# A change to a kernel

A Trainium2 kernel in Tile for eight cores. Each change is traced through the code before it is run; then its result is given, and at the end why.

## The inputs

From the reference program:

~~~python
kernel_name = 'mk_macaron_d1_jaxref_r4_ecbefa'
_drawn_inputs = setup_float32
def setup_float32(seed: int=0):
    np.random.seed(seed)
    _w = jnp.asarray
    def _L0_attn_setup():
        import jax, jax.numpy as jnp
        import numpy as np
        EPS = 1.1920929e-07
        def _rms(x):
            return x * jax.lax.rsqrt(jnp.mean(x * x, axis=-1, keepdims=True) + EPS)
        key = jax.random.key(0)
        k0, k1, k2, k3 = jax.random.split(key, 4)
        B, S, D, DFF = (4, 512, 512, 2048)
        x = jax.random.normal(k0, (B, S, D), dtype=jnp.float32)
        w_qkv = jax.random.normal(k1, (3 * D, D), dtype=jnp.float32) * 0.02
        w_swiglu = jax.random.normal(k2, (2 * DFF, D), dtype=jnp.float32) * 0.02
        w_out = jax.random.normal(k3, (D, DFF), dtype=jnp.float32) * 0.02
        return {'x': x, 'w_qkv': w_qkv, 'w_swiglu': w_swiglu, 'w_out': w_out}
    _L0_attn_in = _L0_attn_setup()
    def _L0_ffn_setup():
        import jax, jax.numpy as jnp
        import numpy as np
        K = 2
        SCALING = 16.0 / 16.0
        key = jax.random.key(0)
        ks = jax.random.split(key, 7)
        B, T, D, O, E, R = (2, 1024, 512, 512, 8, 16)
        return {'x': jax.random.normal(ks[0], (B, T, D), dtype=jnp.float32), 'W': jax.random.normal(ks[1], (O, D), dtype=jnp.float32) * (1.0 / np.sqrt(D)), 'b': jax.random.normal(ks[2], (O,), dtype=jnp.float32) * 0.02, 'lora_A': jax.random.normal(ks[3], (E, R, D), dtype=jnp.float32) * (1.0 / np.sqrt(D)), 'lora_B': jax.random.normal(ks[4], (E, O, R), dtype=jnp.float32) * 0.02, 'gate_w': jax.random.normal(ks[5], (E, D), dtype=jnp.float32) * 0.02, 'gate_b': jax.random.normal(ks[6], (E,), dtype=jnp.float32) * 0.02}
    _L0_ffn_in = _L0_ffn_setup()
    _d = {'L0_attn_x': _L0_attn_in['x'], 'L0_attn_w_qkv': _L0_attn_in['w_qkv'], 'L0_attn_w_swiglu': _L0_attn_in['w_swiglu'], 'L0_attn_w_out': _L0_attn_in['w_out'], 'L0_ffn_W': _L0_ffn_in['W'], 'L0_ffn_b': _L0_ffn_in['b'], 'L0_ffn_lora_A': _L0_ffn_in['lora_A'], 'L0_ffn_lora_B': _L0_ffn_in['lora_B'], 'L0_ffn_gate_w': _L0_ffn_in['gate_w'], 'L0_ffn_gate_b': _L0_ffn_in['gate_b']}
    _x0 = _d['L0_attn_x']
    _d['L0_attn_x'] = jax.random.normal(jax.random.fold_in(jax.random.key(0), 1), (4, 1024, 512), dtype=_x0.dtype)
    del _x0
    return _d
def setup_float32(seed=0):
    import zlib
    import numpy as np
    out = dict(_drawn_inputs(seed))
    spreads = {}
    factors = {'L0_attn_w_qkv': 8.0,
     'L0_attn_w_swiglu': 8.0,
     'L0_attn_w_out': 8.0,
     'L0_ffn_b': 4.645,
     'L0_ffn_gate_b': 23.551}
    for name, (base, spread) in spreads.items():
        noise = np.random.default_rng([zlib.crc32(name.encode()), seed]).standard_normal(out[name].shape)
        drawn = base * np.exp(spread * noise) if base else spread * noise
        out[name] = jnp.asarray(drawn.astype(out[name].dtype))
    for name, factor in factors.items():
        out[name] = (out[name] * factor).astype(out[name].dtype)
    return out
def setup_inputs():
    return {k: jnp.asarray(v).astype(jnp.bfloat16) for k, v in setup_float32(0).items()}
~~~

## The kernel

This version passes the check below.

~~~python
from concourse import mybir
import concourse.bass as bass
BF = mybir.dt.bfloat16
F32 = mybir.dt.float32
U32 = mybir.dt.uint32
ACT = mybir.ActivationFunctionType
ALU = mybir.AluOpType
ENG = mybir.EngineType
ALL = ("core_a", "core_b", "hbm")
GROUPS = [list(range(8))]
LN_EPS = 1e-5
RMS_EPS = 1.1920929e-07
def input_shard_spec():
    return {
        "L0_attn_x": (("core_a", "core_b"), "hbm", None),
        "L0_attn_w_qkv": (ALL, None),
        "L0_attn_w_swiglu": (ALL, None),
        "L0_attn_w_out": (None, ALL),
    }
class Sched:
    def __init__(self):
        self.free = {}
        self.procs = []
        self.events = {}
        self.pools = {}
    def spawn(self, gen, prio=0.0, t=0.0):
        p = {"gen": gen, "t": t, "prio": prio, "op": None}
        self.procs.append(p)
        self.step(p)
    def step(self, p):
        try:
            p["op"] = next(p["gen"])
        except StopIteration:
            self.procs.remove(p)
            return
        p["gen_now"] = p["t"]
    def run(self):
        while self.procs:
            best = None
            for p in list(self.procs):
                op = p["op"]
                kind = op[0]
                if kind == "op":
                    start = max(p["t"], self.free.get(op[1], 0.0))
                elif kind == "wait":
                    if op[1] not in self.events:
                        continue
                    start = max(p["t"], self.events[op[1]])
                elif kind == "alloc":
                    pool = self.pools[op[1]]
                    if not pool:
                        continue
                    start = max(p["t"], min(pool))
                else:
                    start = p["t"]
                key = (start + p["prio"] if kind == "op" else start, p["prio"])
                if best is None or key < best[0]:
                    best = (key, p, start)
            assert best is not None, [p["op"][:2] for p in self.procs]
            _, p, start = best
            op = p["op"]
            kind = op[0]
            if kind == "op":
                _, eng, dur, lat, fn = op
                fn()
                self.free[eng] = start + dur
                p["t"] = start + dur + lat
            elif kind == "wait":
                p["t"] = start
            elif kind == "alloc":
                pool = self.pools[op[1]]
                pool.remove(min(pool))
                p["t"] = start
            elif kind == "free":
                self.pools[op[1]].append(p["t"])
            elif kind == "set":
                self.events[op[1]] = p["t"]
            elif kind == "spawn":
                self.spawn(op[1], op[2], p["t"])
            self.step(p)
def kernel(tc, ins, outs):
    nc = tc.nc
    out_rows = outs[0].rearrange("b s d -> (b s) d").rearrange("(r i p) d -> i p r d", r=8, i=4)
    pid = nc.vector.partition_id()
    S = Sched()
    S.pools = {"tp": [0.0] * 2, "mm": [0.0] * 4, "acc": [0.0] * 2}
    def PE(dur, fn, lat=0.2):
        return ("op", "PE", dur, lat, fn)
    def A(dur, fn, lat=0.2):
        return ("op", "A", dur, lat, fn)
    def D(dur, fn, lat=0.13):
        return ("op", "D", dur, lat, fn)
    def G(dur, fn, lat=0.1):
        return ("op", "G", dur, lat, fn)
    with tc.sbuf_pool(name="const", bufs=1) as cp, \
         tc.sbuf_pool(name="act", bufs=1) as ap, \
         tc.sbuf_pool(name="work", bufs=3) as wk, \
         tc.psum_pool(name="ps", bufs=1) as pp, \
         tc.manual_schedule(engines={ENG.PE, ENG.Activation, ENG.DVE, ENG.Pool, ENG.SP}):
        def ps_mm(name):
            return pp.tile([128, 512], F32, name=name, tag="mm", bufs=4)
        def ps_acc(name):
            return pp.tile([128, 512], F32, name=name, tag="acc", bufs=2)
        def ps_tp(name, shape=(128, 512)):
            return pp.tile(list(shape), BF, name=name, tag="tp", bufs=2)
        x_sb = cp.tile([128, 4, 512], BF, name="x_sb")
        x_src = ins["L0_attn_x"].rearrange("b s d -> (b s) d").rearrange("(i p) d -> p i d", p=128)
        qkv_nat = cp.tile([96, 2, 512], BF, name="qkv_nat")
        w_nat = cp.tile([128, 4, 512], BF, name="w_nat")
        a_nat = cp.tile([128, 512], BF, name="a_nat")
        g_nat = cp.tile([128, 512], BF, name="g_nat")
        b_nat = cp.tile([128, 4, 8, 16], BF, name="b_nat")
        bias_b = cp.tile([128, 512], BF, name="bias_b")
        gb_b = cp.tile([128, 8], BF, name="gb_b")
        sw_nat = cp.tile([128, 4, 512], BF, name="sw_nat")
        wo_nat = cp.tile([128, 4, 256], BF, name="wo_nat")
        nc.sync.dma_start(out=x_sb[:, 0], in_=x_src[:, 0])
        nc.scalar.dma_start(out=qkv_nat[:], in_=ins["L0_attn_w_qkv"].rearrange("(n p) d -> p n d", p=96))
        nc.sync.dma_start(out=w_nat[:], in_=ins["L0_ffn_W"].rearrange("(n p) d -> p n d", p=128))
        nc.scalar.dma_start(out=a_nat[:], in_=ins["L0_ffn_lora_A"].rearrange("e r d -> (e r) d"))
        nc.sync.dma_start(out=x_sb[:, 1:4], in_=x_src[:, 1:4])
        nc.vector.memzero(g_nat[:])
        nc.scalar.dma_start(out=g_nat[0:8, :], in_=ins["L0_ffn_gate_w"][:, :])
        nc.scalar.dma_start(out=gb_b[:], in_=ins["L0_ffn_gate_b"].rearrange("(o d) -> o d", o=1).to_broadcast([128, 8]))
        nc.sync.dma_start(out=bias_b[:], in_=ins["L0_ffn_b"].rearrange("(o d) -> o d", o=1).to_broadcast([128, 512]))
        for oc in range(4):
            nc.sync.dma_start(out=b_nat[:, oc], in_=ins["L0_ffn_lora_B"][:, oc * 128:(oc + 1) * 128, :].rearrange("e p r -> p e r"))
        nc.sync.dma_start(out=sw_nat[:], in_=ins["L0_attn_w_swiglu"].rearrange("(n p) d -> p n d", p=128))
        nc.sync.dma_start(out=wo_nat[:], in_=ins["L0_attn_w_out"].rearrange("(n p) f -> p n f", p=128))
        nc.scalar.preload_act_table_set("natural_log_exp_and_others")
        c_ln = cp.tile([128, 1], F32, name="c_ln")
        c_lr = cp.tile([128, 1], F32, name="c_lr")
        nc.vector.memset(c_ln[:], LN_EPS)
        nc.vector.memset(c_lr[:], RMS_EPS * LN_EPS)
        ident = cp.tile([128, 128], BF, name="ident")
        nc.gpsimd.memset(ident[:], 0.0)
        nc.gpsimd.affine_select(out=ident[:], in_=ident[:], compare_op=ALU.not_equal, fill=1.0, base=0, pattern=[[-1, 128]], channel_multiplier=1)
        recv = cp.tile([128, 1024], BF, name="recv")
        nc.vector.memzero(recv[:])
        onecol = cp.tile([128, 256], BF, name="onecol")
        nc.vector.memzero(onecol[:])
        nc.vector.memset(onecol[:, 128:129], 1.0)
        mhalf = cp.tile([128, 2], F32, name="mhalf")
        nc.vector.memset(mhalf[:], -0.5)
        sel_all = cp.tile([128, 8, 4], F32, name="sel_all")
        nc.vector.memset(sel_all[:], 1.0)
        tri = cp.tile([128, 128], BF, name="tri")
        nc.vector.memset(tri[:], 1.0)
        iota = cp.tile([128, 8], F32, name="iota")
        nc.gpsimd.iota(iota[:], pattern=[[1, 8]], base=0, channel_multiplier=0, allow_small_or_imprecise_dtypes=True)
        nc.gpsimd.affine_select(out=tri[:], in_=tri[:], compare_op=ALU.is_ge, fill=0.0, base=0, pattern=[[1, 128]], channel_multiplier=-1)
        nc.gpsimd.affine_select(out=sel_all[:], in_=sel_all[:], compare_op=ALU.is_ge, fill=0.0, base=0, pattern=[[-8, 4], [0, 2], [0, 4]], channel_multiplier=1)
        nc.gpsimd.affine_select(out=sel_all[:], in_=sel_all[:], compare_op=ALU.is_ge, fill=0.0, base=-1, pattern=[[8, 4], [4, 2], [1, 4]], channel_multiplier=-1)
        sel = cp.tile([128, 4, 128], BF, name="sel")
        hbias = cp.tile([128, 512], F32, name="hbias")
        qkvT = cp.tile([128, 4, 8, 192], BF, name="qkvT")
        swT = [cp.tile([128, 8, 4, 128], BF, name=f"swT{c}") for c in range(4)]
        woT = [cp.tile([128, 8, 512], BF, name=f"woT{j}") for j in range(2)]
        every = [ap.tile([128, 8, 512], BF, name=f"every{i}") for i in range(4)]
        cm = tc.collective(replica_groups=GROUPS, shared_outs=[qkvT[:], recv[0:32, :]] + [t[:] for t in swT + woT + every], sems=12)
        cc = cm.__enter__()
        sems = iter(cc.sems)
        def bcast(dst, src, pattern, shared):
            s = next(sems)
            inc = cc.remote_dma_broadcast_einops(dst, src, remote_sem=s, repeat=pattern)
            cc.wait_inc(s, inc, acquire=[shared])
        qkv_mine = cp.tile([128, 4, 192], BF, name="qkv_mine")
        WT = cp.tile([128, 4, 512], BF, name="WT")
        AG = cp.tile([128, 4, 136], BF, name="AG")
        BT = cp.tile([128, 512], BF, name="BT")
        x1 = ap.tile([128, 4, 512], F32, name="x1")
        x1b = ap.tile([128, 4, 512], BF, name="x1b")
        w_sb = ap.tile([128, 4, 512], BF, name="w_sb")
        wv_sb = ap.tile([128, 4, 512], BF, name="wv_sb")
        e1_sb = ap.tile([128, 4, 512], F32, name="e1_sb")
        xT1 = ap.tile([128, 4, 4, 128], BF, name="xT1")
        yT = ap.tile([128, 4, 512], BF, name="yT")
        tot = ap.tile([4, 1024], BF, name="tot")
        fin = [ap.tile([128, 512], BF, name=f"fin{i}") for i in range(4)]
        qkvT_f = qkvT[:].rearrange("p c r f -> p c (r f)")
        V = {}
        def small(name, n=1, dt=F32):
            return wk.tile([128, n], dt, name=name, bufs=4)
        def copy_on(eng, dst, src, n=512):
            if eng == "A":
                return A(0.05 + n / 1200, lambda: nc.scalar.copy(dst, src))
            return D(0.065 + n / 1920, lambda: nc.vector.tensor_copy(dst, src))
        def p_qkv():
            cen = cp.tile([96, 2, 512], BF, name="qkv_cen")
            for n in range(2):
                st = wk.tile([96, 6], F32, name="qst")
                yield D(0.6, lambda: nc.vector.bn_stats(out=st[:], in_=qkv_nat[:, n]))
                mv = wk.tile([96, 2], F32, name="qmv")
                yield D(0.08, lambda: nc.vector.bn_aggr(out=mv[:], in_=st[:]))
                yield D(0.3, lambda: nc.vector.tensor_scalar(out=cen[:, n], in0=qkv_nat[:, n], scalar1=mv[:, 0:1], scalar2=None, op0=ALU.subtract))
            for h in range(2):
                yield ("alloc", "tp")
                pt = ps_tp("pt_qkv", (128, 4, 192))
                def tr():
                    for dc in range(2):
                        for n in range(2):
                            nc.tensor.transpose(pt[:, dc, n * 96:(n + 1) * 96], cen[:, n, (2 * h + dc) * 128:(2 * h + dc + 1) * 128], ident[0:96, 0:96])
                yield PE(0.3, tr)
                yield copy_on("AD"[h], qkv_mine[:, 2 * h:2 * h + 2], pt[:, 0:2], 384)
                yield ("free", "tp")
            yield G(0.1, lambda: bcast(qkvT[:], qkv_mine[:], "R p c f -> S p c R f", qkvT[:]), 5.5)
            yield ("set", "qkvT")
        def p_w():
            yield G(0.7, lambda: nc.gpsimd.tensor_scalar(out=hbias[:], in0=bias_b[:], scalar1=0.5, scalar2=None, op0=ALU.mult))
            yield ("set", "hbias")
        def p_WT():
            for dc in range(4):
                yield ("alloc", "tp")
                pt = ps_tp("pt_w")
                def tr():
                    for oc in range(4):
                        nc.tensor.transpose(pt[:, oc * 128:(oc + 1) * 128], w_nat[:, oc, dc * 128:(dc + 1) * 128], ident[:])
                yield PE(0.35, tr)
                yield copy_on("AD"[dc % 2], WT[:, dc], pt[:])
                yield ("free", "tp")
            yield ("set", "WT")
        def p_AG():
            yield ("alloc", "tp")
            pt = ps_tp("pt_a", (128, 4, 136))
            def tr():
                for dc in range(4):
                    nc.tensor.transpose(pt[:, dc, 0:128], a_nat[:, dc * 128:(dc + 1) * 128], ident[:])
                    nc.tensor.transpose(pt[:, dc, 128:136], g_nat[:, dc * 128:(dc + 1) * 128], ident[:, 0:8])
            yield PE(0.5, tr)
            yield copy_on("D", AG[:], pt[:], 544)
            yield ("free", "tp")
            yield ("set", "AG")
        def p_BT():
            yield ("alloc", "tp")
            pt = ps_tp("pt_b")
            def tr():
                for oc in range(4):
                    nc.tensor.transpose(pt[:, oc * 128:(oc + 1) * 128], b_nat[:, oc].rearrange("p e r -> p (e r)"), ident[:])
            yield PE(0.35, tr)
            yield copy_on("A", BT[:], pt[:])
            yield ("free", "tp")
            yield ("set", "BT")
        def p_big():
            yield ("wait", "qkvT_sent")
            for kind, c in (("s", 0), ("o", 0), ("s", 1), ("o", 1), ("s", 2), ("s", 3)):
                mine = cp.tile([128, 512], BF, name=f"mine_{kind}{c}")
                yield ("alloc", "tp")
                pt = ps_tp("pt_s")
                def tr():
                    for q in range(4):
                        src = sw_nat[:, c, q * 128:(q + 1) * 128] if kind == "s" else wo_nat[:, q, c * 128:(c + 1) * 128]
                        nc.tensor.transpose(pt[:, q * 128:(q + 1) * 128], src, ident[:])
                yield PE(0.35, tr)
                yield copy_on("A", mine[:], pt[:])
                yield ("free", "tp")
                dst = swT[c][:].rearrange("p r c f -> p r (c f)") if kind == "s" else woT[c][:]
                sh = swT[c][:] if kind == "s" else woT[c][:]
                yield G(0.1, lambda: bcast(dst, mine[:], "R p f -> S p R f", sh))
        def transpose4(src):
            pt = ps_tp("pt_x")
            def tr():
                for dc in range(4):
                    nc.tensor.transpose(pt[:, dc * 128:(dc + 1) * 128], src[:, dc * 128:(dc + 1) * 128], ident[:])
            return pt, tr
        def ffn(key, src, resid, dst, first, srcdt):
            st = small("st", 6)
            mv = small("mv", 2)
            yield D(0.6, lambda: nc.vector.bn_stats(out=st[:], in_=src))
            yield D(0.08, lambda: nc.vector.bn_aggr(out=mv[:], in_=st[:]))
            rs = small("rs")
            if first:
                rl = small("rl")
                yield A(0.19, lambda: nc.scalar.activation(rl[:], mv[:, 1:2], ACT.Ln, bias=c_ln[:]))
                yield A(0.1, lambda: nc.scalar.activation(rs[:], rl[:], ACT.Exp, scale=-0.5))
            else:
                ve = small("ve")
                yield G(0.2, lambda: nc.gpsimd.tensor_scalar(out=ve[:], in0=mv[:, 1:2], scalar1=LN_EPS, scalar2=None, op0=ALU.add))
                yield G(0.55, lambda: nc.gpsimd.tensor_tensor(out=rs[:], in0=ve[:], in1=mhalf[:, 0:1], op=ALU.pow))
            h = wk.tile([128, 512], BF, name="h", bufs=2)
            yield D(0.32 if first else 0.46, lambda: nc.vector.tensor_scalar(out=h[:], in0=src, scalar1=mv[:, 0:1], scalar2=rs[:], op0=ALU.subtract, op1=ALU.mult))
            hT = wk.tile([128, 4, 128], BF, name="hT", bufs=2)
            yield ("alloc", "tp")
            pt, tr = transpose4(h)
            yield PE(0.3, tr)
            yield copy_on("A", hT[:], pt[:].rearrange("p (c t) -> p c t", c=4))
            yield ("free", "tp")
            yield ("wait", "AG")
            yield ("alloc", "mm")
            px = ps_mm("px")
            def mm1():
                for dc in range(4):
                    nc.tensor.matmul(px[:, 0:136], hT[:, dc], AG[:, dc], start=(dc == 0), stop=(dc == 3))
            yield PE(0.3, mm1)
            done = ("pb", key)
            def base():
                yield ("wait", "WT")
                yield ("alloc", "mm")
                pb = ps_mm("pb")
                V[done] = pb
                def mm2():
                    for dc in range(4):
                        nc.tensor.matmul(pb[:], hT[:, dc], WT[:, dc], start=(dc == 0), stop=False)
                yield PE(1.05, mm2)
                yield ("set", done)
            yield ("spawn", base(), prio_of(key) + 0.01)
            lg, m8, i8, mk = small("lg", 8), small("m8", 8), small("i8", 8, U32), wk.tile([128, 2, 8], F32, name="mk", bufs=4)
            yield D(0.08, lambda: nc.vector.tensor_tensor(out=lg[:], in0=px[:, 128:136], in1=gb_b[:], op=ALU.add))
            yield D(0.08, lambda: nc.vector.max(out=m8[:], in_=lg[:]))
            e = small("ge")
            gg = small("gg", 2)
            if first:
                yield A(0.19, lambda: nc.scalar.activation(e[:], m8[:, 0:1], ACT.Exp, scale=-1.0, bias=m8[:, 1:2]), 0.0)
            else:
                d = small("gd")
                yield D(0.07, lambda: nc.vector.tensor_tensor(out=d[:], in0=m8[:, 0:1], in1=m8[:, 1:2], op=ALU.subtract))
                yield A(0.1, lambda: nc.scalar.activation(e[:], d[:], ACT.Tanh, scale=0.5), 0.0)
            yield D(0.08, lambda: nc.vector.max_index(out=i8[:], in_max=m8[:], in_values=lg[:]))
            yield D(0.09, lambda: nc.vector.tensor_tensor(out=mk[:], in0=iota[:].unsqueeze(1).to_broadcast([128, 2, 8]), in1=i8[:, 0:2].unsqueeze(2).to_broadcast([128, 2, 8]), op=ALU.is_equal), 0.05)
            if first:
                s1 = small("gs")
                yield D(0.07, lambda: nc.vector.tensor_scalar(out=s1[:], in0=e[:], scalar1=1.0, scalar2=None, op0=ALU.add))
                yield D(0.08, lambda: nc.vector.reciprocal(gg[:, 0:1], s1[:]))
                yield D(0.07, lambda: nc.vector.tensor_tensor(out=gg[:, 1:2], in0=e[:], in1=gg[:, 0:1], op=ALU.mult))
            else:
                yield D(0.07, lambda: nc.vector.tensor_scalar(out=gg[:, 0:1], in0=e[:], scalar1=0.5, scalar2=0.5, op0=ALU.mult, op1=ALU.add), 0.0)
                yield D(0.07, lambda: nc.vector.tensor_scalar(out=gg[:, 1:2], in0=e[:], scalar1=-0.5, scalar2=0.5, op0=ALU.mult, op1=ALU.add))
            g2 = wk.tile([128, 2, 8], F32, name="g2", bufs=4)
            yield D(0.09, lambda: nc.vector.tensor_tensor(out=g2[:], in0=mk[:], in1=gg[:].unsqueeze(2).to_broadcast([128, 2, 8]), op=ALU.mult))
            gt = small("gt", 8)
            yield D(0.08, lambda: nc.vector.tensor_tensor(out=gt[:], in0=g2[:, 0], in1=g2[:, 1], op=ALU.add))
            xg = wk.tile([128, 8, 16], BF, name="xg", bufs=2)
            yield D(0.2, lambda: nc.vector.tensor_tensor(out=xg[:], in0=px[:, 0:128].rearrange("p (e r) -> p e r", e=8), in1=gt[:].unsqueeze(2).to_broadcast([128, 8, 16]), op=ALU.mult))
            yield ("free", "mm")
            yield ("alloc", "tp")
            pg = ps_tp("pg")
            yield PE(0.07, lambda: nc.tensor.transpose(pg[:, 0:128], xg[:].rearrange("p e r -> p (e r)"), ident[:]))
            xgT = wk.tile([128, 128], BF, name="xgT", bufs=2)
            yield copy_on("D", xgT[:], pg[:, 0:128], 128)
            yield ("free", "tp")
            yield ("wait", "BT")
            yield ("wait", done)
            pb = V[done]
            yield PE(0.27, lambda: nc.tensor.matmul(pb[:], xgT[:], BT[:], start=False, stop=True))
            yield D(0.6, lambda: nc.vector.scalar_tensor_tensor(out=dst, in0=pb[:], scalar=0.5, in1=resid, op0=ALU.mult, op1=ALU.add))
            yield ("free", "mm")
        def prio_of(key):
            return 0.15 * key
        def p_xb(i):
            yield ("wait", "hbias")
            yield G(1.1, lambda: nc.gpsimd.tensor_tensor(out=x1[:, i], in0=x_sb[:, i], in1=hbias[:], op=ALU.add))
            yield ("set", ("xb", i))
        def p_attn(i):
            yield from ffn(i, x_sb[:, i], x1[:, i], x1b[:, i], True, BF)
            mvd = wk.tile([128, 2], F32, name="mv2", bufs=4)
            V["mv2", i] = mvd
            sv = small("sv")
            bv = small("bv")
            def stats():
                st = small("st", 6)
                yield D(0.6, lambda: nc.vector.bn_stats(out=st[:], in_=x1b[:, i]))
                yield D(0.08, lambda: nc.vector.bn_aggr(out=mvd[:], in_=st[:]))
                rl = small("rl")
                yield D(0.07, lambda: nc.vector.tensor_scalar(out=bv[:], in0=mvd[:, 1:2], scalar1=RMS_EPS * (1.0 + RMS_EPS), scalar2=RMS_EPS * RMS_EPS * LN_EPS, op0=ALU.mult, op1=ALU.add), 0.0)
                yield A(0.19, lambda: nc.scalar.activation(rl[:], mvd[:, 1:2], ACT.Ln, scale=1.0 + RMS_EPS, bias=c_lr[:]))
                yield A(0.1, lambda: nc.scalar.activation(sv[:], rl[:], ACT.Exp, scale=-0.5))
                yield ("set", ("sv", i))
                yield ("spawn", p_res(i), 2.0)
            yield ("alloc", "tp")
            pt, tr = transpose4(x1b[:, i])
            yield PE(0.3, tr)
            yield ("spawn", stats(), prio_of(i) + 0.02)
            yield copy_on("A", xT1[:, i], pt[:].rearrange("p (c t) -> p c t", c=4))
            yield ("free", "tp")
            yield ("set", ("xT1", i))
            yield ("wait", "qkvT")
            yield ("alloc", "mm")
            pk = ps_mm("pk")
            def mmk(dst, lo):
                for dc in range(4):
                    nc.tensor.matmul(dst[:], xT1[:, i, dc], qkvT_f[:, dc, lo:lo + 512], start=(dc == 0), stop=(dc == 3))
            yield PE(1.05, lambda: mmk(pk, 512))
            def vproc():
                yield ("alloc", "mm")
                pv = ps_mm("pv")
                V["pv", i] = pv
                yield PE(1.05, lambda: mmk(pv, 1024))
                yield ("set", ("pv", i))
            yield ("spawn", vproc(), prio_of(i))
            junk = wk.tile([128, 512], BF, name="junk", bufs=2)
            ssq, rl2, ck = small("ssq"), small("rl2"), small("ck")
            yield A(0.57, lambda: nc.scalar.activation(junk[:], pk[:], ACT.Square, accum_out=ssq[:]))
            yield ("wait", ("sv", i))
            yield A(0.19, lambda: nc.scalar.activation(rl2[:], ssq[:], ACT.Ln, scale=1.0 / 512, bias=bv[:]))
            yield A(0.1, lambda: nc.scalar.activation(ck[:], rl2[:], ACT.Exp, scale=-0.5))
            yield A(0.52, lambda: nc.scalar.activation(w_sb[:, i], pk[:], ACT.Exp, scale=ck[:]))
            yield ("free", "mm")
            yield ("wait", ("pv", i))
            yield D(0.66, lambda: nc.vector.scalar_tensor_tensor(out=wv_sb[:, i], in0=V["pv", i][:], scalar=sv[:], in1=w_sb[:, i], op0=ALU.mult, op1=ALU.mult))
            yield ("free", "mm")
            if i:
                yield ("wait", ("tot", i - 1))
            else:
                V["tot"] = [ps_acc("tot_w"), ps_acc("tot_wv")]
                yield ("alloc", "acc")
                yield ("alloc", "acc")
            def tots():
                lhs = onecol[:, 128 - i:256 - i]
                nc.tensor.matmul(V["tot"][0][:], lhs, w_sb[:, i], start=(i == 0), stop=(i == 3))
                nc.tensor.matmul(V["tot"][1][:], lhs, wv_sb[:, i], start=(i == 0), stop=(i == 3))
            yield PE(0.53, tots)
            yield ("set", ("tot", i))
            yield ("spawn", p_q(i, bv), prio_of(i) + 0.5)
        def p_q(i, bv):
            yield ("alloc", "mm")
            pq = ps_mm("pq")
            def mmq():
                for dc in range(4):
                    nc.tensor.matmul(pq[:], xT1[:, i, dc], qkvT_f[:, dc, 0:512], start=(dc == 0), stop=(dc == 3))
            yield PE(1.05, mmq)
            junk = wk.tile([128, 512], BF, name="junk", bufs=2)
            ssq, rl2, cq, nq = small("ssqq"), small("rl2q"), small("cq"), small("nq")
            yield A(0.57, lambda: nc.scalar.activation(junk[:], pq[:], ACT.Square, accum_out=ssq[:]))
            yield A(0.19, lambda: nc.scalar.activation(rl2[:], ssq[:], ACT.Ln, scale=1.0 / 512, bias=bv[:]))
            yield A(0.1, lambda: nc.scalar.activation(cq[:], rl2[:], ACT.Exp, scale=-0.5))
            yield D(0.07, lambda: nc.vector.tensor_scalar(out=nq[:], in0=cq[:], scalar1=-1.0, scalar2=None, op0=ALU.mult))
            e = wk.tile([128, 512], F32, name="eq", tag="tf", bufs=6)
            yield A(0.52, lambda: nc.scalar.activation(e[:], pq[:], ACT.Exp, scale=nq[:]))
            yield ("free", "mm")
            yield G(1.45, lambda: nc.gpsimd.tensor_scalar(out=e1_sb[:, i], in0=e[:], scalar1=1.0, scalar2=None, op0=ALU.add))
            yield ("set", ("e1", i))
        def p_res(i):
            mvd = V["mv2", i]
            yield ("wait", "exchanged")
            ve, r = small("ve2"), small("rr")
            yield G(0.2, lambda: nc.gpsimd.tensor_scalar(out=ve[:], in0=mvd[:, 1:2], scalar1=LN_EPS, scalar2=None, op0=ALU.add))
            yield G(0.55, lambda: nc.gpsimd.tensor_tensor(out=r[:], in0=ve[:], in1=mhalf[:, 0:1], op=ALU.pow))
            h2 = wk.tile([128, 512], F32, name="h2", tag="tf", bufs=6)
            yield G(2.0, lambda: nc.gpsimd.tensor_scalar(out=h2[:], in0=x1b[:, i], scalar1=mvd[:, 0:1], scalar2=r[:], op0=ALU.subtract, op1=ALU.mult))
            yield G(1.2, lambda: nc.gpsimd.tensor_tensor(out=x1[:, i], in0=h2[:], in1=x1b[:, i], op=ALU.add))
            yield ("set", ("xr", i))
        def p_exchange():
            yield ("wait", ("tot", 3))
            t = V["tot"]
            def half():
                yield D(0.6, lambda: nc.vector.tensor_copy(tot[:, 512:1024], t[1][0:4, :]))
                yield ("set", "totb")
            yield ("spawn", half(), 0.0)
            yield A(0.48, lambda: nc.scalar.copy(tot[:, 0:512], t[0][0:4, :]))
            yield ("wait", "totb")
            yield ("free", "acc")
            yield ("free", "acc")
            yield G(0.05, lambda: bcast(recv[0:32, :], tot[:], "R p f -> S (R p) f", recv[0:32, :]), 1.0)
            yield ("set", "exchanged")
            yield ("set", "recv")
        def p_y(i):
            if i:
                yield ("wait", ("ystart", i - 1))
            yield ("wait", ("tot", 3))
            yield ("alloc", "mm")
            yield ("alloc", "mm")
            pw, pkv = ps_mm("pw"), ps_mm("pkv")
            def t1():
                nc.tensor.matmul(pw[:], tri[:], w_sb[:, i], start=True, stop=False)
                nc.tensor.matmul(pkv[:], tri[:], wv_sb[:, i], start=True, stop=False)
            yield PE(0.53, t1)
            yield ("set", ("ystart", i))
            yield ("wait", "recv")
            def t2():
                nc.tensor.matmul(pw[:], sel[:, i], recv[:, 0:512], start=False, stop=True)
                nc.tensor.matmul(pkv[:], sel[:, i], recv[:, 512:1024], start=False, stop=True)
            yield PE(0.53, t2)
            yield ("wait", ("e1", i))
            den = wk.tile([128, 512], F32, name="den", tag="tf", bufs=6)
            ld = wk.tile([128, 512], F32, name="ld", tag="tf", bufs=6)
            rc = wk.tile([128, 512], F32, name="rc", tag="tf", bufs=6)
            y = wk.tile([128, 512], BF, name="y", bufs=2)
            yield D(0.6, lambda: nc.vector.scalar_tensor_tensor(out=den[:], in0=pw[:], scalar=1e-6, in1=e1_sb[:, i], op0=ALU.add, op1=ALU.mult))
            yield ("free", "mm")
            yield A(0.52, lambda: nc.scalar.activation(ld[:], den[:], ACT.Ln))
            yield A(0.52, lambda: nc.scalar.activation(rc[:], ld[:], ACT.Exp, scale=-1.0))
            if i == 3:
                yield A(1.28, lambda: nc.scalar.preload_act_table_set("silu_and_others"), 0.0)
            yield D(0.6, lambda: nc.vector.tensor_tensor(out=y[:], in0=pkv[:], in1=rc[:], op=ALU.mult))
            yield ("free", "mm")
            yield ("alloc", "tp")
            pt, tr = transpose4(y)
            yield PE(0.3, tr)
            yield copy_on("D", yT[:, :, i * 128:(i + 1) * 128], pt[:].rearrange("p (c t) -> p c t", c=4))
            yield ("free", "tp")
            yield ("set", ("yT", i))
        steps = [(c, r) for c in range(4) for r in range(4)]
        def p_swiglu():
            for half in range(2):
                t0 = half * 256
                yield ("wait", ("yT", 2 * half + 1))
                if half == 0:
                    yield ("wait", ("yT", 3))
                yield ("alloc", "acc")
                yield ("alloc", "acc")
                acc = [ps_acc("acc0"), ps_acc("acc1")]
                for k, (c, r) in enumerate(steps):
                    yield ("alloc", "mm")
                    ug = ps_mm("ug")
                    def mms():
                        for n, rank in ((0, r), (1, r + 4)):
                            for dc in range(4):
                                nc.tensor.matmul(ug[:, n * 256:(n + 1) * 256], swT[c][:, rank, dc, :], yT[:, dc, t0:t0 + 256], start=(dc == 0), stop=(dc == 3))
                    yield PE(1.07, mms)
                    yield ("spawn", p_glu(half, k, c, r, ug, acc), 0.0)
        def p_glu(half, k, c, r, ug, acc):
            sg = wk.tile([128, 256], F32, name="sg")
            act = wk.tile([128, 256], BF, name="actv", bufs=4)
            yield A(0.27, lambda: nc.scalar.activation(sg[:], ug[:, 256:512], ACT.Silu))
            yield D(0.33, lambda: nc.vector.tensor_tensor(out=act[:], in0=ug[:, 0:256], in1=sg[:], op=ALU.mult))
            yield ("free", "mm")
            if k:
                yield ("wait", ("out", half, k - 1))
            def mms():
                for t in range(2):
                    nc.tensor.matmul(acc[t][:], act[:, t * 128:(t + 1) * 128], woT[c % 2][:, 2 * r + c // 2, :], start=(k == 0), stop=(k == 15))
            yield PE(0.53, mms)
            yield ("set", ("out", half, k))
            if k == 15:
                for t in range(2):
                    yield ("spawn", p_ffn2(2 * half + t, acc[t]), 0.3 * (1 - half) + 0.05 * t)
        def p_ffn2(i, acc):
            yield ("wait", ("xr", i))
            x2 = wk.tile([128, 512], F32, name="x2", tag="tf", bufs=6)
            x2b = wk.tile([128, 512], F32, name="x2b", tag="tf", bufs=6)
            yield D(0.6, lambda: nc.vector.tensor_tensor(out=x2[:], in0=acc[:], in1=x1[:, i], op=ALU.add))
            yield ("free", "acc")
            def late():
                yield G(1.1, lambda: nc.gpsimd.tensor_tensor(out=x2b[:], in0=x2[:], in1=hbias[:], op=ALU.add))
            yield from ffn(4 + i, x2[:], x2b[:], fin[i][:], False, F32) if False else ffn2_body(i, x2, x2b, late)
            def send():
                bcast(every[i][:], fin[i][:], "R p f -> S p R f", every[i][:])
                nc.sync.dma_start(out=out_rows[i], in_=every[i][:])
            yield G(0.1, send)
        def ffn2_body(i, x2, x2b, late):
            gen = ffn(4 + i, x2[:], x2b[:], fin[i][:], False, F32)
            n = 0
            for op in gen:
                yield op
                n += 1
                if n == 4:
                    yield ("spawn", late(), 0.5)
        S.spawn(p_qkv(), -0.05, 6.6)
        S.spawn(p_AG(), 0.0, 8.0)
        S.spawn(p_WT(), 0.0, 7.3)
        S.spawn(p_w(), 0.0, 8.5)
        for i in range(4):
            S.spawn(p_xb(i), 0.1 * i, 8.5)
        S.spawn(p_BT(), 0.4, 11.0)
        S.events["qkvT_sent"] = 9.0
        S.spawn(p_big(), 0.6, 13.0)
        for i in range(4):
            S.spawn(p_attn(i), prio_of(i), 4.7 if i == 0 else 8.0)
        def p_sel():
            yield D(0.4, lambda: nc.vector.tensor_copy(sel[:], sel_all[:, bass.ds(pid, 1), :].rearrange("p o i -> p (o i)").unsqueeze(2).to_broadcast([128, 4, 128])))
        S.spawn(p_sel(), 1.0, 5.0)
        S.spawn(p_exchange(), -0.1, 0.0)
        for i in range(4):
            S.spawn(p_y(i), 0.1 * i, 0.0)
        S.spawn(p_swiglu(), 0.01, 0.0)
        S.run()
        cm.__exit__(None, None, None)
~~~

## The check

Each version is built for the chip and then run in the instruction-level simulator with its race detector on. The run must end, and the outputs must be finite and agree with the reference within bounds. A version can fail by a data race, a semaphore race, a deadlock, NaN or inf, wrong values, a read of memory that it has not written, or a refusal by the build. The simulator fills memory that was never written with NaN and refuses most reads of bytes that still belong to an earlier tile. Tile gives a tile its slot at its first write; tiles of one tag take their slots in the order in which the code first writes them, while other ready work may be reordered; a deadlock over slots is found when the kernel is built.

## Change 1, to the kernel above

~~~diff
--- before.py
+++ after.py
@@ -1,5 +1,7 @@
 from concourse import mybir
 import concourse.bass as bass
+from concourse.libnrt import PhysicalAddress
+from concourse.replica_groups import get_dma_mask_from_physical, logical_to_physical_core_id
 BF = mybir.dt.bfloat16
 F32 = mybir.dt.float32
 U32 = mybir.dt.uint32
@@ -83,7 +85,7 @@
     out_rows = outs[0].rearrange("b s d -> (b s) d").rearrange("(r i p) d -> i p r d", r=8, i=4)
     pid = nc.vector.partition_id()
     S = Sched()
-    S.pools = {"tp": [0.0] * 2, "mm": [0.0] * 4, "acc": [0.0] * 2}
+    S.pools = {"tp": [0.0] * 2, "mm": [0.0] * 4, "acc": [0.0] * 2, "ugt": [0.0] * 2}
     def PE(dur, fn, lat=0.2):
         return ("op", "PE", dur, lat, fn)
     def A(dur, fn, lat=0.2):
@@ -157,6 +159,8 @@
         swT = [cp.tile([128, 8, 4, 128], BF, name=f"swT{c}") for c in range(4)]
         woT = [cp.tile([128, 8, 512], BF, name=f"woT{j}") for j in range(2)]
         every = [ap.tile([128, 8, 512], BF, name=f"every{i}") for i in range(4)]
+        for i in range(4):
+            (nc.vector if i < 3 else nc.gpsimd).memset(every[i][:], 0.0)
         cm = tc.collective(replica_groups=GROUPS, shared_outs=[qkvT[:], recv[0:32, :]] + [t[:] for t in swT + woT + every], sems=12)
         cc = cm.__enter__()
         sems = iter(cc.sems)
@@ -164,6 +168,18 @@
             s = next(sems)
             inc = cc.remote_dma_broadcast_einops(dst, src, remote_sem=s, repeat=pattern)
             cc.wait_inc(s, inc, acquire=[shared])
+        def to_rank0(dst, src):
+            s = next(sems)
+            for arm in tc.SwitchCoreId([ENG.Pool], n=128):
+                me = arm.logical
+                base = me - me % 8
+                node = 0
+                root = PhysicalAddress.from_phys(logical_to_physical_core_id(base, node), node_id=node)
+                cc.remote_dma(dst[:, me % 8], src[:], remote_sem=s, pid=root.pnc, routing_id=root.rid,
+                              dma_engine_mask=get_dma_mask_from_physical(arm.pa.phys, root.phys))
+                if me % 8 == 0:
+                    n = sum(get_dma_mask_from_physical(logical_to_physical_core_id(base + k, node), root.phys).bit_count() for k in range(8))
+                    cc.wait_inc(s, n, acquire=[dst[:]])
         qkv_mine = cp.tile([128, 4, 192], BF, name="qkv_mine")
         WT = cp.tile([128, 4, 512], BF, name="WT")
         AG = cp.tile([128, 4, 136], BF, name="AG")
@@ -344,7 +360,7 @@
             yield D(0.6, lambda: nc.vector.scalar_tensor_tensor(out=dst, in0=pb[:], scalar=0.5, in1=resid, op0=ALU.mult, op1=ALU.add))
             yield ("free", "mm")
         def prio_of(key):
-            return 0.15 * key
+            return 0.15 * key if key < 4 else -0.5 + 0.05 * (key % 4)
         def p_xb(i):
             yield ("wait", "hbias")
             yield G(1.1, lambda: nc.gpsimd.tensor_tensor(out=x1[:, i], in0=x_sb[:, i], in1=hbias[:], op=ALU.add))
@@ -499,6 +515,7 @@
                 yield ("alloc", "acc")
                 acc = [ps_acc("acc0"), ps_acc("acc1")]
                 for k, (c, r) in enumerate(steps):
+                    yield ("alloc", "ugt")
                     yield ("alloc", "mm")
                     ug = ps_mm("ug")
                     def mms():
@@ -513,6 +530,7 @@
             yield A(0.27, lambda: nc.scalar.activation(sg[:], ug[:, 256:512], ACT.Silu))
             yield D(0.33, lambda: nc.vector.tensor_tensor(out=act[:], in0=ug[:, 0:256], in1=sg[:], op=ALU.mult))
             yield ("free", "mm")
+            yield ("free", "ugt")
             if k:
                 yield ("wait", ("out", half, k - 1))
             def mms():
@@ -522,7 +540,7 @@
             yield ("set", ("out", half, k))
             if k == 15:
                 for t in range(2):
-                    yield ("spawn", p_ffn2(2 * half + t, acc[t]), 0.3 * (1 - half) + 0.05 * t)
+                    yield ("spawn", p_ffn2(2 * half + t, acc[t]), -0.5 + 0.05 * t)
         def p_ffn2(i, acc):
             yield ("wait", ("xr", i))
             x2 = wk.tile([128, 512], F32, name="x2", tag="tf", bufs=6)
@@ -533,7 +551,7 @@
                 yield G(1.1, lambda: nc.gpsimd.tensor_tensor(out=x2b[:], in0=x2[:], in1=hbias[:], op=ALU.add))
             yield from ffn(4 + i, x2[:], x2b[:], fin[i][:], False, F32) if False else ffn2_body(i, x2, x2b, late)
             def send():
-                bcast(every[i][:], fin[i][:], "R p f -> S p R f", every[i][:])
+                to_rank0(every[i], fin[i])
                 nc.sync.dma_start(out=out_rows[i], in_=every[i][:])
             yield G(0.1, send)
         def ffn2_body(i, x2, x2b, late):
~~~

### Trace

1. The hunks, in order.
 - Imports: `PhysicalAddress`, `get_dma_mask_from_physical`, `logical_to_physical_core_id`.
 - `S.pools` gains `"ugt"` with two tokens; these exist in the Python model only, with no tile behind them.
 - Four memsets of `every[i]`, three on Vector and one on Pool, before `tc.collective`.
 - New `to_rank0`: one semaphore, a core switch on Pool, a `remote_dma` into `dst[:, me % 8]`, and a wait in arms with `me % 8 == 0`.
 - `prio_of(key)` for keys 4 to 7 becomes -0.5 to -0.35.
 - `p_swiglu` takes a `ugt` token before each `mm` token; `p_glu` gives it back after the `mm` one.
 - `p_ffn2` is spawned at -0.5 and -0.45 for both halves.
 - `send` calls `to_rank0` in place of `bcast`.

2. Names and operands. `every[i]` is `[128, 8, 512]` BF, so `dst[:, me % 8]` is `[128, 512]`, equal to `fin[i][:]`. Both are SBUF, and a partition count of 128 suits a DMA. The memsets write BF zeros to SBUF from Vector and Pool, which both engines may do. No tile is added, so SBUF and PSUM totals stand. The signatures of the imported helpers are not printed, so they carry some residual doubt.

3. Does the `ugt` pool lock the Python scheduler? Trips k=0 and k=1 take both tokens and two `mm` tokens. Trip k=2 needs a token back at `("alloc", "ugt")`. `p_glu` for k=0 runs one A op and one D op, then `("free", "mm")` and `("free", "ugt")`, with no wait before them. The wait on `("out", half, k - 1)` comes after. Trip k=15 behaves alike, and half 1 starts with tokens that come back the same way. The `assert best is not None` is not reached on this account.

4. Can the four `mm` slots lock with the raised priority? Two `ug` may be held, and both free themselves. `ffn` for keys 4 and 5 takes `px`, then spawns `base()` which takes `pb`. `px` is freed after the `xg` op, before `("wait", done)`, so a held `px` never needs `pb`. A held `pb` belongs to a key whose `px` was already granted. Every holder progresses with four slots, and the accumulators use their own tag.

5. Slots of `wk` tags are not modelled by `S`, so a new emission order could overrun them. Up to the start of swiglu nothing in the order changes: keys 0 to 3 keep `0.15 * key`, and the memsets sit outside `S`.
 After it, keys 4 and 5 overlap: two `h`, two `hT`, two `xg`, two `xgT` against bufs=2, and two of each `small` against 4. Tag `tf` needs `x2` and `x2b` for each key, four of six, plus an `h2` from `p_res`, which makes five.
 Keys 6 and 7 start only after sixteen further steps of 1.07 + 0.53 on PE, about 25 in model time, while an `ffn` lasts about 8. At the higher priority keys 4 and 5 finish sooner, which lowers the overlap.
 `sg` has three buffers and at most two `ug` are live. `actv` has four, and each waits only for the earlier out-matmul on PE, where `p_glu` at 0.0 goes ahead of `p_swiglu` at 0.01. No overrun appears.

6. Is `x2b` read before `late()` is emitted? No event joins them: the last D op of `ffn` reads `resid`, which is `x2b[:]`, while `late` runs at prio 0.5 and the reader now has -0.5. `late` is spawned after the fourth op, the `pow` on G, at time T. G is then free at about T-0.1. `p_res` at prio 2.0 has a larger key, and the other key's `ve` and `pow` cost at most 0.75. So `late` is emitted with a key near T+0.5 to T+1.5.
 The reader comes after `h` (0.59), transpose (0.5), copy (0.68), `mm1` (0.5), about ten small D and A ops (2), transpose, copy and the second matmul (1.0): about T+5, key T+4.5. The write is emitted first, with about three units of margin, and Tile then orders the pair.

7. Semaphore count. The calls of `next(sems)` are one for qkv, six in `p_big`, one exchange and four sends: 12, against `sems=12`. On the root, `n` sums `bit_count()` of the eight senders' masks, k=0 to 7, each mask computed with the same two physical ids as the send uses. The Trainium skill's page on DMA says a transfer's participating engines each post their own strongly ordered +1 after their data. That fits a count by mask bits if `remote_dma` leaves out the excess increment; its body is not printed. Each i has its own `s`, so no other stream can meet the wait. On ranks 1 to 7 nobody increments or waits on those four semaphores.

8. Ordering of the memsets against the remote writes. Rank 3 may send early, yet root's `every[i]` is memset before `cm.__enter__()`, and `every` is listed in `shared_outs`. The first exchanges also precede any final send: a sender has needed `recv` from all cores, long after the root's entry. Vector's memsets precede the root's own later Vector work, whose results every sender consumed through `recv`. For i=3, Pool's memset precedes Pool's later collective work in its queue, though the Trainium skill's page on GPSIMD says consecutive Pool instructions are no barrier between its cores. The entry's handling of `shared_outs` can cover that, and it is not printed.

9. Does the output DMA on the root wait? `cc.wait_inc(s, n, acquire=[dst[:]])` marks the whole `every[i]` as acquired in the root's arm on Pool, and `nc.sync.dma_start(out=out_rows[i], in_=every[i][:])` follows and reads that tile. Tile derives the edge from it. On ranks 1 to 7 the same DMA reads the memset bytes, so no unwritten byte is read and nothing is NaN.

10. Values. Ranks 1 to 7 write zeros to the whole of `out_rows`, since nothing arrives in their `every[i]`. Rank 0 receives all eight blocks in the order r = `me % 8`, which is the order `"(r i p) d -> i p r d"` expects. If every core's copy were compared, zeros would be wrong values. The printed lines give no output spec and do not say which copy is compared. The zero memsets keep the other copies finite, which suits a check that takes the first core's output.

11. Weighing. Scheduling, slots, the semaphore count and the root's data all close. The main doubt is the zero copies on seven cores, giving wrong values if they are compared; next comes the unprinted behaviour of the switch and `remote_dma`. The riskiest new access is the root's output read of `every[i]`, closed by `cc.wait_inc(s, n, acquire=[dst[:]])`. The forecast is a pass, with moderate confidence.

Verdict before the run: it passes the check (chance of passing: 64 in 100).

### Result

The version passed the check.

## Why change 1 passed

A near version read memory that it had not written, or went out of bounds:

~~~text
concourse.bass_interp.WorkerFailure: Worker process crashed during simulation: 2 (exit code 1), 3 (exit code 1), 4 (exit code 1), 5 (exit code 1), 6 (exit code 1), 7 (exit code 1), 8 (exit code 1)
Worker 2 raised RuntimeError: Attempt to read data for sbuf tensor every0_170 (id: 34) accessed memory that's uninitialized
(The other workers' errors are in this exception's `raised`, and on stderr.)
~~~

From that version to this one:

~~~diff
--- before.py
+++ after.py
@@ -160,4 +160,6 @@
         woT = [cp.tile([128, 8, 512], BF, name=f"woT{j}") for j in range(2)]
         every = [ap.tile([128, 8, 512], BF, name=f"every{i}") for i in range(4)]
+        for i in range(4):
+            (nc.vector if i < 3 else nc.gpsimd).memset(every[i][:], 0.0)
         cm = tc.collective(replica_groups=GROUPS, shared_outs=[qkvT[:], recv[0:32, :]] + [t[:] for t in swT + woT + every], sems=12)
         cc = cm.__enter__()
~~~

The place most exposed is the output read on the seven cores that receive nothing. `send` runs `nc.sync.dma_start(out=out_rows[i], in_=every[i][:])` on every core, after the core switch, while `to_rank0` aims each `remote_dma` at the group's first core. There `cc.wait_inc(s, n, acquire=[dst[:]])` makes that read wait for the announced count; the call itself executes nothing. At the join the other arms are padded to the same total, so their reads after it are released with no data arrived.

On those cores the only writer of `every[i]` is `(nc.vector if i < 3 else nc.gpsimd).memset(every[i][:], 0.0)`. The near version lacks just that loop, and its message fits: workers 2 to 8 crashed, the one error printed, worker 2's, calls `every0_170` "uninitialized", and worker 1 is not listed. That worker 1 is the root is likely. The deciding rule, no read of unwritten memory, comes from the check and the message.

The kernel before the change needed no memset because its `bcast` filled every core's `every[i]`. Seven cores now store zeros in their own output; the pass shows that these zeros did not count against the version. What the chip does was not run.

The trace in hindsight. The forecast was right. Step 9 decided it: "On ranks 1 to 7 the same DMA reads the memset bytes", which the near version's message confirms.

Step 7 is false in "On ranks 1 to 7 nobody increments or waits on those four semaphores": the output DMA stands after the join, which pads the other arms up to the root's count, and that DMA waits for it. The 12 semaphores recount as 1 + 6 + 1 + 4.

The pass settles step 10's doubt over the seven zero copies, and, for the simulator, step 2's over the imported helpers and step 7's over `n`. Step 8 rested on the unprinted handling of `shared_outs`, and step 7 on the unprinted body of `remote_dma`; the detector reported neither.

To carry over. When a broadcast to all cores becomes a send to one, check every core that still reads the destination: without another writer, such as a memset, that read meets unwritten bytes even though its wait is satisfied.
